# A change to a kernel

A Trainium2 kernel in raw Bass. Each change is traced through the code before it is run; then its result is given, and at the end why.

## The inputs

The reference program's inputs, by name, type and shape:

~~~text
x: float32 [32, 32, 512]
ctx_1024: float32 [32, 257, 512]
mask_BxS2_bf0: bool [32, 257]
L0_xattn_Wq: float32 [512, 1024]
L0_xattn_bq: float32 [1024]
L0_xattn_Wk: float32 [512, 1024]
L0_xattn_bk: float32 [1024]
L0_xattn_Wv: float32 [512, 1024]
L0_xattn_bv: float32 [1024]
L0_xattn_Wo: float32 [1024, 512]
L0_xattn_bo: float32 [512]
L0_attn_w_qkv: float32 [3072, 512]
L0_attn_w_gate: float32 [1024, 512]
L0_attn_w_out: float32 [512, 1024]
L0_ffn_gate_w: float32 [64, 512]
L0_ffn_w_gate: float32 [64, 384, 512]
L0_ffn_w_up: float32 [64, 384, 512]
L0_ffn_w_down: float32 [64, 512, 384]
L1_xattn_Wq: float32 [1024, 512]
L1_xattn_bq: float32 [1024]
L1_xattn_Wk: float32 [1024, 512]
L1_xattn_bk: float32 [1024]
L1_xattn_Wv: float32 [1024, 512]
L1_xattn_bv: float32 [1024]
L1_xattn_Wo: float32 [512, 1024]
L1_xattn_bo: float32 [512]
L1_attn_Wq: float32 [512, 512]
L1_attn_Wk: float32 [512, 512]
L1_attn_Wv: float32 [512, 512]
L1_attn_Wo: float32 [512, 512]
L1_ffn_W_experts: float32 [8, 512, 512]
L1_ffn_b_experts: float32 [8, 512]
L1_ffn_W_router: float32 [8, 512]
L1_ffn_b_router: float32 [8]
~~~

## The kernel

This version passes the check below. Parts that the changes do not touch are left out, as marked.

~~~python
from contextlib import ExitStack, contextmanager
import concourse.bass as bass
from concourse import mybir
F32 = mybir.dt.float32
BF16 = mybir.dt.bfloat16
I32 = mybir.dt.int32
U32 = mybir.dt.uint32
U8 = mybir.dt.uint8
ALU = mybir.AluOpType
ACT = mybir.ActivationFunctionType
AX = mybir.AxisListType
P = 128
B, S, D = 32, 32, 512
TILES = B * S // P
SEQS = P // S
KD = D // P
NCTX = 257
TAIL = NCTX - S
H = 16
DH = 64
HD = H * DH
BANK = 512
EXPERTS, TOPK, CAP, INTER = 64, 8, 128, 384
EXPERTS1, TOPK1 = 8, 2
SLOTS = 4
ROUND = 8
# ... lines 27 to 33 left out
class Count:
    def __init__(self):
        self.n, self.i, self.per = 0, None, 0
    def add(self, k=1):
        self.n += k
    def value(self, back=0):
        n = self.n - back
        return n if self.i is None else self.i * self.per + n
@contextmanager
def rounds(eng, n, per):
    starts = [c.n for c, _ in per]
    with eng.Fori(0, n) as i:
        for c, k in per:
            c.i, c.per = i, k
        yield i
    for (c, k), start in zip(per, starts):
        assert c.n == start + k, (c.n - start, k)
        c.i, c.per, c.n = None, 0, start + k * n
def wait(eng, sem, value):
    if not isinstance(value, int) or value > 0:
        eng.wait_ge(sem, value)
class Counts:
# ... lines 56 to 64 stand in the diff
        self.cross, self.gated, self.rope = cross, gated, rope
        self.width = H * dh
        self.halves = self.width // BANK
        self.chunks = self.width // P
        self.parts = 3 - self.halves
# ... lines 70 to 75 left out
        self.per_proj = self.parts + len(self.early) + len(self.late) + 1
        self.per_tp = 4 + 2 * self.halves + 2
def build(nc, t):
    with ExitStack() as ctx:
        def sb(name, words, dt=F32):
            return ctx.enter_context(nc.sbuf_tensor(name, [P, words], dt))[:, :]
        def sem(name):
            return ctx.enter_context(nc.semaphore(name))
        def carve(buf, base, *sizes):
            for n in sizes:
                assert base + n <= buf.shape[1], (base, n)
                yield buf[:, base:base + n]
                base += n
        x = sb("x", TILES * D)
        arena = sb("arena", 33280)
        work = sb("work", 14464)
        small = sb("small", 1240)
        ident = sb("ident", P)
        psum = ctx.enter_context(nc.psum_tensor("psum", [P, 8 * BANK], F32))[:, :]
        bank = [psum[:, n * BANK:(n + 1) * BANK] for n in range(8)]
        PROJ, SCORE, TP = 0, 2, 6
        W = KD * HD
# ... lines 98 to 101 left out
        wk1, wv1, qp, ut = carve(arena, 0, W, W, KD * H * P, KD * H * P)
        wo1, wq1, bo1 = carve(arena, 24576, W, W, D)
# ... lines 104 to 107 left out
        xn, xnT = carve(work, 0, D, D)
        (ctxh, q, k, v, gate, qT, kT, s, pT, tail0, tail1, rest) = carve(
            work, 2 * D, D, HD, HD, HD, HD, HD, HD, H * P, H * P, KD * TAIL, KD * TAIL, D)
# ... lines 111 to 114 left out
        (logit, prob, sel, ranked, chosen, wsel, wrest, eq, selb, cumb, posm, slotinfo, iota128,
         onehot0, onehot1, xg0, xg1, xgT0, xgT1, gtanh, hid0, hid1, y0, y1,
         stats_all, mv_all, var_all, half_all, root_all, step_all) = carve(
            work, 2 * D, EXPERTS, EXPERTS, EXPERTS, TOPK, TOPK, EXPERTS, EXPERTS, TOPK * EXPERTS,
            EXPERTS // 2, EXPERTS // 2, TILES * EXPERTS, TILES * EXPERTS * INFO // 2, CAP,
            TILES * CAP // 2, TILES * CAP // 2, D, D, D, D, INTER, INTER, INTER, D, D,
            6 * TILES, 2 * TILES, TILES, TILES, TILES, TILES)
        chosen_u = chosen.bitcast(U32)
# ... lines 123 to 133 stand in the diff
            at[0] += n
            assert at[0] <= 1240, at
            return small[:, at[0] - n:at[0]]
        stats, mv, var, half, root, step = some(6), some(2), some(1), some(1), some(1), some(1)
        negmax, total, inv, restp = some(H), some(H), some(H), some(H)
        blockmask, causal, apart = some(P), some(P), some(P)
        keymask = some(TILES * S)
        keymask_u8 = some(TILES * S // 4)
        csum = some(KD * SEQS)
        top, rsum, rinv = some(1), some(1), some(1)
# ... lines 144 to 154 stand in the diff
                                         "k1", "v1", "q1", "o1", "ctx_last", "bias_q1", "bias1", "bo1", "rope", "alibi", "aq1", "ak1", "av1", "ao1",
                                         "tables1", "experts1")}
        s_ctxh, s_tail_used = sem("ctx_head_loaded"), sem("ctx_tail_summed")
        s_tail = [sem("ctx_tail_even_loaded"), sem("ctx_tail_odd_loaded")]
        s_rest = sem("ctx_rest_ready")
        s_ready = sem("small_tables_ready")
        s_xn = sem("xn_ready")
# ... lines 162 to 167 stand in the diff
        s_out = sem("stored")
        s_xn_d, s_x_d, s_x_back = sem("xn_rows_written"), sem("x_rows_written"), [sem("x_tile0_back"), sem("x_back")]
        s_logit, s_exp, s_sel = sem("logits_ready"), sem("routing_exp_ready"), sem("choice_ready")
        s_ew = [sem(f"expert_weights_{j}") for j in range(SLOTS)]
        s_onehot, s_idx, s_slot = sem("onehot_ready"), sem("slots_full"), sem("slots_ready")
        s_gather = [sem("gathered_even"), sem("gathered_odd")]
        s_xgt, s_xgt_free = sem("slots_turned"), sem("slots_turned_taken")
        s_g, s_gu, s_gtanh, s_h = sem("gate_full"), sem("up_full"), sem("expert_tanh_ready"), sem("hidden_ready")
        s_y, s_y_ready = sem("down_full"), sem("down_ready")
# ... lines 177 to 183 stand in the diff
        attn0 = Attention("attn0", DH, {"q": "qkv0", "gate": "gate0", "out": "out0"}, gated=True)
        attn1 = Attention("attn1", D // H, {"q": "aq1", "k": "ak1", "v": "av1", "out": "ao1"}, rope=True)
        weights = {(attn1, "q"): awq1, (attn1, "k"): awk1, (attn1, "v"): awv1, (attn1, "out"): awo1, (xattn0, "q"): wq0, (xattn0, "k"): wk0, (xattn0, "v"): wv0, (xattn0, "rest"): wv0,
                   (xattn0, "out"): wo0, (attn0, "gate"): wgate0, (attn0, "out"): wout0}
        for n, which in enumerate("qkv"):
            weights[attn0, which] = wqkv0[:, n * W:(n + 1) * W]
        def moving(st, which, half_):
# ... lines 191 to 202 stand in the diff
            for j, src in enumerate(pieces):
                done = nc.tensor.transpose(to[:, j * P:(j + 1) * P], src, ident[:, :])
            done.then_inc(s_tp, 1)
            c.tp.add()
        def pe_turn_xn(pe, c, parts, banks=2):
            c.xn.add()
            wait(pe, s_xn, c.xn.value())
            n = KD // parts
            for part in range(parts):
                def emit(to):
                    for j in range(n):
                        at = (part * n + j) * P
                        done = nc.tensor.transpose(to[:, j * P:(j + 1) * P], xn[:, at:at + P], ident[:, :])
                    return done
                pe_project(pe, c, emit, banks)
        def attention_pe(pe, st, c):
            def projections(blocks, first=False):
                for which, half_ in blocks:
# ... lines 221 to 234 left out
                    def emit(to):
                        for j in range(KD):
                            done = nc.tensor.matmul(to, src[:, j * P:(j + 1) * P], w[:, j, :],
                                                    start=(j == 0), stop=(j == KD - 1))
                        return done
                    pe_project(pe, c, emit)
            def turn_probs():
                for g in st.order:
                    c.p.add()
                    wait(pe, s_p, c.p.value())
                    pe_transpose(pe, c, [s[:, (4 * g + j) * P:(4 * g + j + 1) * P] for j in range(4)])
            def first_half(first=False):
# ... lines 247 to 249 left out
                wait(pe, s_proj_free, c.proj.value())
                projections(st.early, first)
            def turn_qk():
                wait(pe, s_proj_free, c.proj.value(len(st.late)))
# ... lines 254 to 257 left out
            def scores(turned):
                wait(pe, s_tp_free, turned)
                for h in range(H):
                    ch, off = divmod(h * st.dh, P)
# ... lines 262 to 267 left out
            def values():
                for m, g in enumerate(st.order):
                    wait(pe, s_tp_free, c.tp.value(3 - m))
                    for n in range(4 * g, 4 * g + 4):
                        at = st.places[n] * st.dh
# ... lines 273 to 275 left out
            def turn_out():
                c.o.add()
                wait(pe, s_o_ready, c.o.value())
                n = st.chunks // 2
                for part in range(2):
                    pe_transpose(pe, c, [o[:, (part * n + j) * P:(part * n + j + 1) * P] for j in range(n)])
            def project_out():
                wait(pe, s_tp_free, c.tp.value())
                w = weights[st, "out"].rearrange("p (k n) -> p k n", k=st.chunks)
                def emit(to):
                    for j in range(st.chunks):
                        done = nc.tensor.matmul(to, oT[:, j * P:(j + 1) * P], w[:, j, :],
                                                start=(j == 0), stop=(j == st.chunks - 1))
                    return done
                pe_project(pe, c, emit)
            first_half(True)
            wait(pe, s_proj_free, c.proj.value(1))
# ... lines 293 to 298 left out
            with rounds(pe, TILES - 1, counts):
# ... lines 300 to 302 left out
                turned = turn_qk()
# ... lines 304 to 310 left out
        def route_pe(pe, c):
            def tile():
                pe_turn_xn(pe, c, 2)
                wait(pe, s_proj_free, c.proj.value())
# ... lines 315 to 324 left out
                wait(pe, s_sel, c.sel.value())
# ... lines 326 to 330 left out
        def experts_pe(pe, c):
            def slots_of(e, r):
# ... lines 333 to 335 left out
                for j in range(TILES):
                    at = ROUND * r + e
# ... lines 338 to 350 left out
            def gate_up(e, r):
                wait(pe, s_ew[e % SLOTS], 32 * r + 16 * (e // SLOTS) + 16)
                wait(pe, s_xgt_free, ROUND * r + e + 1)
                for m in range(2):
                    w = slots[e % SLOTS][:, m * KD * INTER:(m + 1) * KD * INTER]
                    to = bank[e % 2 * 2 + m]
                    for n in range(INTER // P):
                        for j in range(KD):
                            at = j * INTER + n * P
# ... lines 360 to 386 left out
        def cross_pe(pe, c):
            qpv = qp.rearrange("p (c b n) -> p c b n", c=KD, b=SEQS)
            utv = ut.rearrange("p (c h n) -> p c h n", c=KD, h=H)
            def project_q(behind):
                wait(pe, s_proj_free, c.proj.value(behind))
                w = wq1.rearrange("p (k n) -> p k n", k=KD)
                for half_ in range(2):
                    def emit(to):
                        for j in range(KD):
                            done = nc.tensor.matmul(to, xnT[:, j * P:(j + 1) * P], w[:, j, half_ * BANK:(half_ + 1) * BANK],
                                                    start=(j == 0), stop=(j == KD - 1))
                        return done
                    pe_project(pe, c, emit)
            def turn_q():
                for half_ in range(2):
# ... lines 402 to 427 stand in the diff
                for rt in range(4):
                    for j in range(KD):
                        done = nc.tensor.matmul(bank[SCORE + rt][:, 0:NCTX], qpv[:, j, b, rt * P:(rt + 1) * P],
                                                ctxT[b % 2][:, j * NCTX:(j + 1) * NCTX], start=(j == 0), stop=(j == KD - 1))
                    done.then_inc(s_s, 1)
# ... lines 433 to 444 stand in the diff
                            at = kc * D + j * P
                            done = nc.tensor.matmul(to, ctxr[b % 2][:, at:at + P], pT1[:, kc * 4 * P:(kc + 1) * 4 * P],
                                                    start=(kc == 0), stop=(kc == 1))
                        return done
                    pe_project(pe, c, emit)
# ... lines 450 to 471 stand in the diff
                pe_project(pe, c, emit)
# ... lines 473 to 495 stand in the diff
            pe_turn_xn(pe, c, 1)
# ... lines 497 to 508 stand in the diff
        def moe1_pe(pe, c):
            pe.wait_ge(s_w["experts1"], 16 * EXPERTS1)
            pe.wait_ge(s_w["tables1"], 16 * TABLES1)
            wait(pe, s_proj_free, c.proj.value())
            def tile():
                pe_turn_xn(pe, c, 2, 4)
                wait(pe, s_proj_free, c.proj.value())
                def product(w, n):
                    def emit(to):
                        for j in range(KD):
                            done = nc.tensor.matmul(to[:, 0:n], xnT[:, j * P:(j + 1) * P], w[:, j * n:(j + 1) * n],
                                                    start=(j == 0), stop=(j == KD - 1))
                        return done
# ... lines 522 to 526 left out
                wait(pe, s_wmat, c.wmat.value())
                pe_transpose(pe, c, [wmat])
                wait(pe, s_tp_free, c.tp.value())
# ... lines 530 to 551 left out
        def layernorm(dve, i):
# ... lines 553 to 561 left out
            nc.vector.tensor_scalar(xn, xt, mv[:, 0:1], root, ALU.subtract, ALU.mult).then_inc(s_xn, 1)
# ... lines 563 to 573 left out
        def dve_take(dve, c, op, banks=2):
            c.proj.add()
            wait(dve, s_proj, c.proj.value())
            op(bank[PROJ + (c.proj.n - 1) % banks]).then_inc(s_proj_free, 1)
# ... lines 578 to 586 left out
        def attention_dve(dve, st, c):
            def take(blocks, then=lambda n: None):
                for n, (which, half_) in enumerate(blocks):
                    part = slice(half_ * BANK, (half_ + 1) * BANK)
                    def op(src):
                        if which in "qk" and st.rope:
                            to, at = {"q": (q, 0), "k": (k, 2 * D)}[which]
                            cos, sin = rope[:, at:at + D], rope[:, at + D:at + 2 * D]
                            swapped = gate[:, 0:D] if which == "q" else gate[:, D:2 * D]
                            turned = swapped.rearrange("p (n two) -> p n two", two=2)
                            pairs, sins = (a.rearrange("p (n two) -> p n two", two=2) for a in (src, sin))
                            nc.vector.tensor_tensor(to[:, part], src, cos, ALU.mult)
                            for n in range(2):
                                nc.vector.tensor_tensor(turned[:, :, n], pairs[:, :, 1 - n], sins[:, :, n], ALU.mult)
                            dve.drain()
                            return nc.vector.tensor_tensor(to[:, part], to[:, part], swapped, ALU.add)
                        if which == "q":
                            if st.cross:
                                return nc.vector.scalar_tensor_tensor(q[:, part], src, st.dh ** -0.5, bq0[:, part],
                                                                      ALU.mult, ALU.add)
                            return nc.vector.tensor_scalar(q[:, part], src, st.dh ** -0.5, None, ALU.mult)
                        if which == "gate":
                            return nc.vector.tensor_copy(gate[:, part], src)
                        if which == "rest":
                            return nc.vector.scalar_tensor_tensor(vrest[:, part], bv0[:, part], float(TAIL), src,
                                                                  ALU.mult, ALU.add)
                        to = {"k": k, "v": v}[which]
                        if st.cross:
                            return nc.vector.tensor_tensor(to[:, part], src, {"k": bk0, "v": bv0}[which][:, part], ALU.add)
                        return nc.vector.tensor_copy(to[:, part], src)
# ... lines 617 to 621 left out
            def sum_tail(b):
# ... lines 623 to 626 left out
                if b == SEQS - 1:
                    dve.drain()
                    nc.vector.tensor_copy(rest.rearrange("p (c n) -> p c n", n=S),
                                          csum.unsqueeze(2).broadcast_to([P, KD * SEQS, S])).then_inc(s_rest, 1)
            def take_early():
                take(st.early, sum_tail if st.cross else lambda n: None)
            def mask_scores(i):
# ... lines 634 to 639 left out
                for m, g in enumerate(st.order):
                    c.s.add()
                    wait(dve, s_s, c.s.value())
                    part = s[:, 4 * g * P:4 * (g + 1) * P].rearrange("p (h n) -> p h n", h=4)
# ... lines 644 to 727 left out
        def route_dve(dve, c):
            def normalise(i):
                xt = x[:, bass.ds(i * D, D)]
                wait(dve, s_xn_d, i * 16)
                nc.vector.tensor_scalar(xn, xt, mv_all[:, bass.ds(i * 2, 1)], root_all[:, bass.ds(i, 1)],
                                        ALU.subtract, ALU.mult).then_inc(s_xn, 1)
            def choose(i, meanwhile=lambda: None):
# ... lines 735 to 740 left out
                wait(dve, s_exp, c.route.value())
# ... lines 742 to 759 left out
                nc.vector.tensor_copy(selb, sel).then_inc(s_sel, 1)
# ... lines 761 to 783 left out
        def experts_dve(dve, c):
            posv = posm.rearrange("p (t e) -> p t e", t=TILES)
            def ask(e, r):
                wait(dve, s_idx, ROUND * r + e - 1)
                at = ROUND * r + e
# ... lines 789 to 792 left out
                nc.vector.tensor_tensor(onehot[e % 2].rearrange("p (t n) -> p t n", t=TILES),
                                        iota128.unsqueeze(1).broadcast_to([P, TILES, CAP]),
                                        place.broadcast_to([P, TILES, CAP]), ALU.is_equal).then_inc(s_onehot, 1)
# ... lines 796 to 810 left out
            def silu_up(e, r):
# ... lines 812 to 815 left out
                nc.vector.scalar_tensor_tensor(hid[e % 2], gtanh, 0.5, bank[e % 2 * 2 + 1][:, 0:INTER],
                                               ALU.mult, ALU.mult).then_inc(s_h, 1)
            def take_down(e, r):
                wait(dve, s_scatter, 128 * r + 16 * (e - 2) + 16)
                wait(dve, s_y, ROUND * r + e + 1)
                nc.vector.tensor_scalar(y[e % 2], bank[5 + e % 2], wslot[:, e % ROUND:e % ROUND + 1], None,
                                        ALU.mult).then_inc(s_y_ready, 1)
# ... lines 823 to 837 left out
        def cross_dve(dve, c):
            qpv = qp.rearrange("p (c b h n) -> p c b h n", c=KD, b=SEQS, h=H)
            utv = ut.rearrange("p (c h b n) -> p c h b n", c=KD, h=H, b=SEQS)
            def take_q():
                for half_ in range(2):
                    part = slice(half_ * BANK, (half_ + 1) * BANK)
                    dve_take(dve, c, lambda src: nc.vector.scalar_tensor_tensor(
                        q1[:, part], src, DH ** -0.5, bq1[:, part], ALU.mult, ALU.add))
            def keys_bias():
                dve.drain()
                nc.vector.tensor_tensor(qk, q1, bk1, ALU.mult)
                dve.drain()
                nc.vector.tensor_reduce(ctok, qk.rearrange("p (h n) -> p h n", h=H), AX.X, ALU.add)
                dve.drain()
                for b in range(SEQS):
# ... lines 853 to 859 stand in the diff
                for rt in range(4):
                    c.s.add()
                    wait(dve, s_s, c.s.value())
                    nc.vector.tensor_reduce(negmax[:, rt:rt + 1], bank[SCORE + rt][:, 0:NCTX], AX.X, ALU.max, negate=True)
                dve.drain()
                cb = crow[:, b * 4:b * 4 + 4]
# ... lines 866 to 905 stand in the diff
                dve.drain()
# ... lines 907 to 929 stand in the diff
            layernorm(dve, 0)
            dve.wait_ge(s_w["bias_q1"], 16)
            nc.vector.tensor_scalar(bq1, bq1, DH ** -0.5, None, ALU.mult)
            dve.drain()
# ... lines 934 to 949 stand in the diff
            nc.vector.tensor_copy(step, step).then_inc(s_end["xattn1"], 1)
        def moe1_dve(dve, c):
            dve.wait_ge(s_w["tables1"], 16 * TABLES1)
            nc.vector.memset(wmat, 0.0)
            dve.drain()
            def tile(i):
# ... lines 956 to 961 left out
                wait(dve, s_exp, c.route.value())
# ... lines 963 to 988 left out
        def act_take(act, c, to):
            c.tp.add()
            wait(act, s_tp, c.tp.value())
            src = bank[TP + (c.tp.n - 1) % 2]
            nc.scalar.copy(to, src[:, 0:to.free_size()]).then_inc(s_tp_free, 1)
        def attention_act(act, st, c):
# ... lines 995 to 998 left out
            def exps():
                if st.gated:
                    c.gate.add()
                    wait(act, s_gate, c.gate.value())
                    nc.scalar.activation(gate, gate, ACT.Tanh, scale=0.5).then_inc(s_gate_tanh, 1)
                for m, g in enumerate(st.order):
                    c.sm.add()
                    wait(act, s_sm, c.sm.value())
                    if m == 3 and st.cross:
                        nc.scalar.activation(restp, restp, ACT.Exp)
                    for n in range(4 * g, 4 * g + 4):
                        part = s[:, n * P:(n + 1) * P]
                        done = nc.scalar.activation(part, part, ACT.Exp, bias=negmax[:, n:n + 1],
                                                    accum_out=total[:, n:n + 1])
                    done.then_inc(s_p, 1)
# ... lines 1014 to 1032 left out
        def route_act(act, c):
            with rounds(act, TILES, [(c.route, 1)]) as i:
                act.wait_ge(s_xn, i + 2 * TILES + 1)
                act.dma_start(xn_d[bass.ds(i * P, P), :], xn).then_inc(s_xn_d, 16)
                c.route.add()
                wait(act, s_logit, c.route.value())
                nc.scalar.activation(prob, logit, ACT.Exp, bias=top, accum_out=rsum).then_inc(s_exp, 1)
        def experts_act(act, c):
            def turned(e, r):
                wait(act, s_xgt, ROUND * r + e + 1)
                nc.scalar.copy(xgT[e % 2], bank[4]).then_inc(s_xgt_free, 1)
            def tanh(e, r):
                wait(act, s_h, ROUND * r + e)
                wait(act, s_g, ROUND * r + e + 1)
                nc.scalar.activation(gtanh, bank[e % 2 * 2][:, 0:INTER], ACT.Tanh, scale=0.5).then_inc(s_gtanh, 1)
# ... lines 1048 to 1050 left out
            def eight(r, final):
                for e in range(ROUND):
                    if not (final and e >= ROUND - 1):
                        tanh(e + 1, r)
                    if not (final and e >= ROUND - 2):
                        turned(e + 2, r)
            with act.Fori(0, EXPERTS // ROUND - 1) as r:
# ... lines 1058 to 1085 stand in the diff
            def tile():
                c.route.add()
                wait(act, s_logit, c.route.value())
                nc.scalar.activation(prob1, logit1, ACT.Exp, bias=top, accum_out=rsum).then_inc(s_exp, 1)
# ... lines 1090 to 1128 left out
        def _(pool):
# ... lines 1130 to 1132 left out
            pool.wait_ge(s_end["attn0"], 1)
# ... lines 1134 to 1153 left out
            def scatter(e, r):
# ... lines 1155 to 1157 left out
                pool.indirect_dma_start(x_d, bass.IndirectOffsetOnAxis(
                    ap=sidx.bitcast(U32)[:, e % ROUND:e % ROUND + 1], axis=0), y[e % 2], None,
                    bounds_check=B * S - 1, oob_is_err=False, compute_op=ALU.add).then_inc(s_scatter, 16)
# ... lines 1161 to 1174 left out
        def _(sp):
# ... lines 1176 to 1178 left out
            def load_row(to, name, s_):
                sp.dma_start(to, t[name].partition_broadcast(P)).then_inc(s_, 16)
            def load_head(i):
                sp.dma_start(ctxh, t["ctx_head"][bass.ds(i * P, P), :]).then_inc(s_ctxh, 16)
            def load_tail(b, i):
                sp.dma_start(tail[b % 2], t["ctx_tail"][bass.ds((i * SEQS + b) * P, P), :]).then_inc(s_tail[b % 2], 16)
# ... lines 1185 to 1198 left out
            sp.dma_start(keymask_u8.bitcast(U8), t["mask"]).then_inc(s_const, 16)
# ... lines 1200 to 1206 left out
            def load_tile(i, projected):
                for b in range(SEQS):
                    if b == 2:
                        sp.wait_ge(s_proj, projected)
                        load_head(i)
                    sp.wait_ge(s_tail_used, i * SEQS + b - 1)
# ... lines 1213 to 1217 left out
            sp.wait_ge(s_proj, TILES * xattn0.per_proj - len(xattn0.late) - 1)
            load(wgate0, "gate0", KD, s_w["gate0"])
            load(wout0, "out0", HD // P, s_w["out0"])
            sp.wait_ge(s_end["xattn0"], 1)
# ... lines 1222 to 1224 left out
            for j in range(SLOTS):
                if j == 2:
                    sp.wait_ge(s_end["attn0"], 1)
                sp.dma_start(slots[j], t["experts0"][j * P:(j + 1) * P, :]).then_inc(s_ew[j], 16)
            with sp.Fori(1, EXPERTS // SLOTS) as r:
                for j in range(SLOTS):
                    sp.wait_ge(s_y, r * 4 - 3 + j)
                    sp.dma_start(slots[j], t["experts0"][bass.ds((r * SLOTS + j) * P, P), :]).then_inc(s_ew[j], 16)
            sp.wait_ge(s_scatter, 16 * EXPERTS)
# ... lines 1234 to 1249 stand in the diff
                if isinstance(i, int) and b < 2:
                    load_columns(b, i * SEQS + b)
                    load_rows(b, i * SEQS + b)
                    return
                sp.wait_ge(s_s, (i * SEQS + b - 1) * 4 + before_s)
                load_columns(b, i * SEQS + b)
                sp.wait_ge(s_proj, i * CROSS_TILE + before + mixed[b - 2] if b >= 2
                           else (i - 1) * CROSS_TILE + before + mixed[b + 2])
                load_rows(b, i * SEQS + b)
            load_ctx(0, 0)
            load_ctx(1, 0)
            sp.dma_start(x[:, D:].rearrange("p (t d) -> p t d", t=TILES - 1),
# ... lines 1262 to 1281 stand in the diff
            sp.dma_start(alibi, t["alibi"]).then_inc(s_w["alibi"], 16)
            sp.wait_ge(s_end["xattn1"], 1)
            load(awv1, "av1", KD, s_w["av1"])
# ... lines 1285 to 1292 left out
            with sp.Fori(0, TILES) as i:
                sp.wait_ge(s_final, i + 1)
                sp.dma_start(t["out"][bass.ds(i * P, P), :], x[:, bass.ds(i * D, D)]).then_inc(s_out, 16)
            sp.wait_ge(s_out, 16 * TILES)
def kernel(**inputs):
# ... lines 1298 to 1305 left out
    ctxT = ctx.reshape(B, NCTX, KD, P).transpose(0, 3, 2, 1)
# ... lines 1307 to 1312 left out
    arrays = {
# ... lines 1314 to 1316 left out
        "mask": np.repeat(a["mask_BxS2_bf0"][:, :S].reshape(TILES, SEQS, S).transpose(1, 0, 2),
                          S, axis=0).reshape(P, TILES * S),
# ... lines 1319 to 1336 left out
    arrays.update({
# ... lines 1338 to 1340 left out
        "iota128": np.tile(np.arange(CAP, dtype=np.float32), (P, 1)),
        "tokens": np.stack([np.stack([token, np.full(P, j), np.ones(P)], -1) for j in range(TILES)], 1)
        .reshape(P, TILES * 3).astype(np.float32),
# ... lines 1344 to 1350 stand in the diff
        "ao1": transposed(a["L1_attn_Wo"]),
        "rope": np.concatenate([cos * scale, sin * scale, cos, sin], axis=1).astype(np.float32),
        "alibi": alibi.reshape(P, H * P).astype(np.float32),
# ... lines 1354 to 1365 left out
~~~

## The check

Each version is built for the chip and then run in the instruction-level simulator with its race detector on. The run must end, and the outputs must be finite and agree with the reference within bounds. A version can fail by a data race, a semaphore race, a deadlock, NaN or inf, wrong values, a read of memory that it has not written, or a refusal by the build. The simulator fills memory that was never written with NaN and refuses most reads of bytes that still belong to an earlier tile. The race detector takes semaphore waits and drains, with what follows from them, as order. Queue order serves between TensorE's matmuls and transposes, except in the row-tile case below; on another engine it does not order a compute instruction's write after an earlier compute instruction's read, whatever the distance. It also counts as data races, when nothing orders them, two engines on one PSUM bank and 32-partition quadrant, reads included; two matmuls from different row tiles of one tiling mode into one bank and quadrant; and two Pool instructions in which different Q7 cores both read or both write the same 16 partitions, the cores being counted from each operand's start partition. A wait on an engine's compute instruction covers its earlier compute instructions. Most reads of SBUF or PSUM bytes last written under another tensor's name are refused, padding included.

## Change 1, to the kernel above

~~~diff
--- before.py
+++ after.py
@@ -56,9 +56,9 @@
     def __init__(self):
         self.xn, self.proj, self.tp, self.p, self.sm = Count(), Count(), Count(), Count(), Count()
         self.s, self.o, self.rest, self.ctxh = Count(), Count(), Count(), Count()
-        self.gate, self.sel, self.wmat, self.route = Count(), Count(), Count(), Count()
+        self.e, self.gate, self.sel, self.wmat, self.route = Count(), Count(), Count(), Count(), Count()
         self.tail = [Count(), Count()]
-        self.ctxT, self.ctxr, self.vlast = [Count(), Count()], [Count(), Count()], Count()
+        self.ctxT, self.ctxr = [Count(), Count()], [Count(), Count()]
 class Attention:
     def __init__(self, name, dh, loads, cross=False, gated=False, rope=False):
         self.name, self.dh, self.loads = name, dh, loads
@@ -123,11 +123,10 @@
         selb, cumb, slotinfo, tri, ones = (b.bitcast(BF16) for b in (selb, cumb, slotinfo, tri, ones))
         onehot, xg, xgT = [onehot0.bitcast(BF16), onehot1.bitcast(BF16)], [xg0, xg1], [xgT0, xgT1]
         hid, y = [hid0, hid1], [y0, y1]
-        (q1, qT1, o1, p1, pT1, ctxT0, ctxr0, ctxT1, ctxr1, vlast, bq1, bk1, bv1) = carve(
-            work, 2 * D, HD, HD, HD, SEQS * NCTX, 2 * SEQS * P, *[KD * NCTX, 2 * D] * 2, HD, HD, HD, HD)
-        ctxT, ctxr = [ctxT0, ctxT1], [ctxr0, ctxr1]
-        oT1, qk = qT1, o1
-        ctx_last = p1[:, 0:KD * B]
+        (q1, qT1, qk, p1, pT1, ctxT0, ctxr0, ctxT1, ctxr1, plast0, plast1, ctx_last, bq1, bk1, bv1) = carve(
+            work, 2 * D, HD, HD, HD, SEQS * NCTX, 2 * SEQS * P, *[KD * NCTX, 2 * D] * 2, H * S, H * S, KD * B, HD, HD, HD // P)
+        ctxT, ctxr, plast = [ctxT0, ctxT1], [ctxr0, ctxr1], [plast0, plast1]
+        oT1 = qT1
         router1, wmat, wT, bexp, brouter, iota8, logit1, prob1, pick, ranked1, chosen1 = carve(
             work, 2 * D, KD * EXPERTS1, P, P, D, *[EXPERTS1] * 7)
         def some(n, at=[0]):
@@ -144,11 +143,9 @@
         gidx, sidx, wslot = carve(keymask_u8, 2 * H, ROUND, ROUND, ROUND)
         fidx, empty, zero, held = some(1), some(1), some(1), some(1)
         ctok, crow, negc = some(H), some(H), some(SEQS)
-        ends = restp[:, 0:2 * SEQS]
-        tok_ends = keymask_u8[:, 0:2 * H]
+        sums = restp[:, 0:SEQS]
         xn_d = nc.dram_tensor("xn_rows", (B * S, D), F32, kind="Internal").ap()
         x_d = nc.dram_tensor("x_rows", (B * S, D), F32, kind="Internal").ap()
-        vlast_d = nc.dram_tensor("last_values", (B, HD), F32, kind="Internal").ap()
         s_x0, s_x = sem("x_tile0_loaded"), sem("x_loaded")
         s_ident, s_const = sem("identity_loaded"), sem("constants_loaded")
         s_w = {n: sem("loaded_" + n) for n in ("q0", "k0", "v0", "o0", "bias_qk0", "bias_vo0", "qkv0", "gate0", "out0", "tables0", "iota128",
@@ -162,6 +159,7 @@
         s_proj, s_proj_free = sem("projection_full"), sem("projection_taken")
         s_tp, s_tp_free = sem("transposed_full"), sem("transposed_taken")
         s_s, s_sm, s_p = sem("scores_full"), sem("scores_masked"), sem("probs_ready")
+        s_e = sem("exponentials_ready")
         s_o, s_o_ready = sem("output_full"), sem("output_ready")
         s_gate, s_gate_tanh = sem("gate_ready"), sem("gate_tanh_ready")
         s_end = {n: sem("finished_" + n) for n in ("xattn0", "attn0", "moe0", "xattn1", "attn1")}
@@ -177,7 +175,6 @@
         s_scatter = sem("scattered")
         s_ctxT = [sem("ctx_columns_even"), sem("ctx_columns_odd")]
         s_ctxr = [sem("ctx_rows_even"), sem("ctx_rows_odd")]
-        s_vlast_d, s_vlast = sem("last_values_written"), sem("last_values_loaded")
         s_held = sem("held")
         s_wmat, s_final = sem("expert_shares_ready"), sem("tile_final")
         xattn0 = Attention("xattn0", DH, {"q": "q0", "k": "k0", "v": "v0", "out": "o0"}, cross=True)
@@ -191,12 +188,17 @@
             w = weights[st, which].rearrange("p (k n) -> p k n", k=KD)
             return w[:, :, half_ * BANK:(half_ + 1) * BANK]
         block = ctx.enter_context(nc.Block())
-        ROUTE_PROJ, CROSS_PROJ = 4, 3 + H
-        CROSS_TILE = CROSS_PROJ + SEQS * 4 + 3
+        ROUTE_PROJ, CROSS_PROJ = 4, 3 + H // 2
+        CROSS_TILE = CROSS_PROJ + SEQS * KD + 3
+        CROSS_TP = 3 * SEQS + 2 + H // 2
         def pe_project(pe, c, emit, banks=2):
             wait(pe, s_proj_free, c.proj.value(banks - 1))
             emit(bank[PROJ + c.proj.n % banks]).then_inc(s_proj, 1)
             c.proj.add()
+        def pe_project_act(pe, c, emit):
+            wait(pe, s_tp_free, c.tp.value(1))
+            emit(bank[TP + c.tp.n % 2]).then_inc(s_tp, 1)
+            c.tp.add()
         def pe_transpose(pe, c, pieces):
             wait(pe, s_tp_free, c.tp.value(1))
             to = bank[TP + c.tp.n % 2]
@@ -402,26 +404,21 @@
                     wait(pe, s_proj_free, c.proj.value(1 - half_))
                     pe_transpose(pe, c, [q1[:, (half_ * 4 + j) * P:(half_ * 4 + j + 1) * P] for j in range(4)])
             def queries_wk():
-                for h in range(H):
-                    if h % 8 == 0:
-                        wait(pe, s_tp_free, c.tp.value(1 - h // 8))
-                    pair, off = h // 2, h % 2 * DH
-                    def emit(to):
-                        for j in range(KD):
-                            at = pair * D + j * P
+                turned = c.tp.value(1), c.tp.value()
+                for pair in range(H // 2):
+                    if pair % 4 == 0:
+                        wait(pe, s_tp_free, turned[pair // 4])
+                    wait(pe, s_proj_free, c.proj.value(1))
+                    wait(pe, s_tp_free, c.tp.value(1))
+                    for j in range(KD):
+                        at = pair * D + j * P
+                        for off, to in ((0, bank[PROJ + c.proj.n % 2]), (DH, bank[TP + c.tp.n % 2])):
                             done = nc.tensor.matmul(to[:, j * P:(j + 1) * P], wk1[off:off + DH, at:at + P],
                                                     qT1[off:off + DH, pair * P:(pair + 1) * P], start=True, stop=True)
-                        return done
-                    pe_project(pe, c, emit)
-            def last_values():
-                w = wv1.rearrange("p (k n) -> p k n", k=KD)
-                for half_ in range(2):
-                    def emit(to):
-                        for j in range(KD):
-                            done = nc.tensor.matmul(to[0:B, :], ctx_last[:, j * B:(j + 1) * B],
-                                                    w[:, j, half_ * BANK:(half_ + 1) * BANK], start=(j == 0), stop=(j == KD - 1))
-                        return done
-                    pe_project(pe, c, emit)
+                            if j == KD - 1:
+                                done.then_inc(s_tp if off else s_proj, 1)
+                    c.proj.add()
+                    c.tp.add()
             def scores(b):
                 c.ctxT[b % 2].add(16)
                 wait(pe, s_ctxT[b % 2], c.ctxT[b % 2].value())
@@ -433,12 +430,13 @@
             def turn_weights():
                 c.p.add(4)
                 wait(pe, s_p, c.p.value())
+                pe_transpose(pe, c, [p1[:, (rt + 1) * NCTX - 1:(rt + 1) * NCTX].broadcast_to([P, P]) for rt in range(4)])
                 for kc in range(2):
                     pe_transpose(pe, c, [p1[:, rt * NCTX + kc * P:rt * NCTX + (kc + 1) * P] for rt in range(4)])
-            def mix(b):
+            def mix(b, turned):
                 c.ctxr[b % 2].add(16)
                 wait(pe, s_ctxr[b % 2], c.ctxr[b % 2].value())
-                wait(pe, s_tp_free, c.tp.value())
+                wait(pe, s_tp_free, turned)
                 for j in range(KD):
                     def emit(to):
                         for kc in range(2):
@@ -450,22 +448,22 @@
             def out_heads(half_):
                 w = wv1.rearrange("p (k n) -> p k n", k=KD)
                 def emit(to):
-                    for h in range(half_ * 8, half_ * 8 + 8):
+                    for pair in range(half_ * 4, half_ * 4 + 4):
                         for j in range(KD):
-                            done = nc.tensor.matmul(to[:, h % 8 * DH:(h % 8 + 1) * DH], utv[:, j, h, :],
-                                                    w[:, j, h * DH:(h + 1) * DH], start=(j == 0), stop=(j == KD - 1))
+                            for r in range(2):
+                                h = pair * 2 + r
+                                done = nc.tensor.matmul(to[r * DH:(r + 1) * DH, pair % 4 * P:(pair % 4 + 1) * P],
+                                                        w[:, j, h * DH:(h + 1) * DH], utv[:, j, h, :],
+                                                        start=(j == 0), stop=(j == KD - 1))
                     return done
                 pe_project(pe, c, emit)
-            def turn_out():
-                for half_ in range(2):
-                    wait(pe, s_proj_free, c.proj.value(1 - half_))
-                    pe_transpose(pe, c, [o1[:, (half_ * 4 + j) * P:(half_ * 4 + j + 1) * P] for j in range(4)])
             def project_out():
                 w = wo1.rearrange("p (k n) -> p k n", k=HD // P)
+                halves = c.proj.value(1), c.proj.value()
                 def emit(to):
                     for j in range(HD // P):
                         if j % 4 == 0:
-                            wait(pe, s_tp_free, c.tp.value(1 - j // 4))
+                            wait(pe, s_proj_free, halves[j // 4])
                         done = nc.tensor.matmul(to, oT1[:, j * P:(j + 1) * P], w[:, j, :],
                                                 start=(j == 0), stop=(j == HD // P - 1))
                     return done
@@ -473,23 +471,26 @@
             def tile(final):
                 for b in range(SEQS - 1):
                     turn_weights()
+                    turned = c.tp.value()
                     scores(b + 1)
-                    mix(b)
+                    mix(b, turned)
                 turn_weights()
+                turned = c.tp.value()
                 if not final:
                     pe_turn_xn(pe, c, 1)
-                mix(SEQS - 1)
+                mix(SEQS - 1, turned)
+                mixed = c.proj.value()
                 if not final:
                     project_q(KD)
                     turn_q()
                     queries_wk()
-                wait(pe, s_proj_free, c.proj.value(0 if final else 2 + H))
+                wait(pe, s_proj_free, mixed)
                 out_heads(0)
                 if not final:
                     wait(pe, s_proj_free, c.proj.value(1))
+                    wait(pe, s_tp_free, c.tp.value())
                     scores(0)
                 out_heads(1)
-                turn_out()
                 project_out()
             for name in ("q1", "k1", "v1"):
                 pe.wait_ge(s_w[name], 16)
@@ -497,12 +498,11 @@
             project_q(0)
             turn_q()
             queries_wk()
-            pe.wait_ge(s_w["ctx_last"], 16)
-            last_values()
-            wait(pe, s_proj_free, c.proj.value(2))
+            wait(pe, s_proj_free, c.proj.value())
+            wait(pe, s_tp_free, c.tp.value())
             scores(0)
             pe.wait_ge(s_w["o1"], 16)
-            with rounds(pe, TILES - 1, [(c.xn, 1), (c.proj, CROSS_TILE), (c.tp, 4 + 2 * SEQS), (c.p, 4 * SEQS),
+            with rounds(pe, TILES - 1, [(c.xn, 1), (c.proj, CROSS_TILE), (c.tp, CROSS_TP), (c.p, 4 * SEQS),
                                         *[(n, 16 * SEQS // 2) for n in c.ctxT + c.ctxr]]):
                 tile(False)
             tile(True)
@@ -853,7 +853,7 @@
                     for n in range(4):
                         nc.vector.tensor_copy(crow[n * S:(n + 1) * S, b * 4:b * 4 + 4], ctok[b * S:(b + 1) * S, n::4])
             def take_queries():
-                for h in range(H):
+                for h in range(0, H, 2):
                     dve_take(dve, c, lambda src: nc.vector.tensor_copy(
                         qpv[:, :, :, h, :], src.rearrange("p (c b n) -> p c b n", c=KD, b=SEQS)))
             def maxima(b):
@@ -866,40 +866,25 @@
                 nc.vector.tensor_tensor(negc, negmax[:, 0:4], cb, ALU.subtract)
                 dve.drain()
                 nc.vector.tensor_tensor(negc, negc, cb, ALU.add).then_inc(s_sm, 1)
-            def move_ends(b):
-                c.p.add(4)
-                wait(dve, s_p, c.p.value())
-                nc.vector.tensor_copy(ends[:, SEQS:], p1.rearrange("p (r n) -> p r n", r=4)[:, :, NCTX - 1])
-                dve.drain()
-                for n in range(4):
-                    nc.vector.tensor_copy(tok_ends[b * S:(b + 1) * S, n * 8:n * 8 + 8], ends[n * S:(n + 1) * S, :])
-            def take_mix(b):
-                for j in range(KD):
-                    dve_take(dve, c, lambda src: nc.vector.tensor_copy(
-                        utv[:, j, :, b, :], src.rearrange("p (h n) -> p h n", h=H)))
-            def last_share():
-                sums, last = (tok_ends.rearrange("p (n k r) -> p k r n", n=4, k=2)[:, k] for k in range(2))
-                dve.drain()
-                nc.vector.reciprocal(inv.rearrange("p (r n) -> p r n", r=4), sums)
-                dve.drain()
-                nc.vector.tensor_tensor(negmax.rearrange("p (r n) -> p r n", r=4), last,
-                                        inv.rearrange("p (r n) -> p r n", r=4), ALU.mult)
-                dve.drain()
-                c.vlast.add(16)
-                wait(dve, s_vlast, c.vlast.value())
-                vl = vlast.rearrange("p (h n) -> p h n", h=H)
-                nc.vector.tensor_tensor(vl, vl, negmax.unsqueeze(2).broadcast_to([P, H, DH]), ALU.mult)
-                dve.drain()
-                nc.vector.tensor_tensor(vlast, vlast, bv1, ALU.add)
+            def normalise():
+                c.e.add(4)
+                wait(dve, s_e, c.e.value())
+                nc.vector.reciprocal(inv[:, 0:4], sums)
+                dve.drain()
+                for rt in range(4):
+                    part = p1[:, rt * NCTX:(rt + 1) * NCTX]
+                    nc.vector.tensor_scalar(part, part, inv[:, rt:rt + 1], None, ALU.mult).then_inc(s_p, 1)
+            def take_mix(b, i, chunks):
+                for j in chunks:
+                    last = ctx_last[:, bass.ds(i * SEQS + j * B + b, 1)]
+                    dve_take(dve, c, lambda src: nc.vector.scalar_tensor_tensor(
+                        utv[:, j, :, b, :], plast[b % 2].rearrange("p (h n) -> p h n", h=H), last,
+                        src.rearrange("p (h n) -> p h n", h=H), ALU.mult, ALU.add))
             def take_heads(half_):
                 part = slice(half_ * BANK, (half_ + 1) * BANK)
-                weight = inv[:, half_ * 8:half_ * 8 + 8].unsqueeze(2).broadcast_to([P, 8, DH])
-                def op(src):
-                    nc.vector.tensor_tensor(o1[:, part].rearrange("p (h n) -> p h n", h=8),
-                                            src.rearrange("p (h n) -> p h n", h=8), weight, ALU.mult)
-                    dve.drain()
-                    return nc.vector.tensor_tensor(o1[:, part], o1[:, part], vlast[:, part], ALU.add)
-                dve_take(dve, c, op)
+                dve_take(dve, c, lambda src: nc.vector.tensor_tensor(
+                    oT1[:, part].rearrange("p (n c) -> p n c", n=4), src.rearrange("p (n c) -> p n c", n=4),
+                    bv1[:, 4 * half_:4 * half_ + 4].unsqueeze(2).broadcast_to([P, 4, P]), ALU.add))
             def add_to_x(i):
                 xt = x[:, bass.ds(i * D, D)]
                 dve_take(dve, c, lambda src: nc.vector.tensor_tensor(xt, xt, src, ALU.add))
@@ -907,23 +892,23 @@
                 nc.vector.tensor_tensor(xt, xt, bo1, ALU.add)
             def tile(i, final):
                 for b in range(SEQS - 1):
-                    move_ends(b)
                     maxima(b + 1)
-                    take_mix(b)
-                move_ends(SEQS - 1)
+                    take_mix(b, i, (0, 1))
+                    normalise()
+                    take_mix(b, i, (2, 3))
                 if not final:
                     dve_take_xn(dve, c, 1)
-                take_mix(SEQS - 1)
+                take_mix(SEQS - 1, i, range(KD))
                 if not final:
                     take_q()
                     take_queries()
                     keys_bias()
-                last_share()
                 take_heads(0)
                 if not final:
                     maxima(0)
                 take_heads(1)
                 if not final:
+                    normalise()
                     layernorm(dve, (i + 2) % TILES)
                 add_to_x(i)
             dve.wait_ge(s_x_back[0], 16)
@@ -934,16 +919,15 @@
             dve_take_xn(dve, c, 1)
             take_q()
             take_queries()
-            for half_ in range(2):
-                part = slice(half_ * BANK, (half_ + 1) * BANK)
-                dve_take(dve, c, lambda src: nc.vector.tensor_copy(vlast[0:B, part], src[0:B, :]))
             dve.wait_ge(s_w["bias1"], 16 * 2)
             keys_bias()
+            maxima(0)
+            normalise()
             dve.wait_ge(s_x_back[1], 16)
             layernorm(dve, 1)
             dve.wait_ge(s_w["bo1"], 16)
-            maxima(0)
-            with rounds(dve, TILES - 1, [(c.proj, CROSS_TILE), (c.s, 4 * SEQS), (c.p, 4 * SEQS), (c.vlast, 16)]) as i:
+            dve.wait_ge(s_w["ctx_last"], 16)
+            with rounds(dve, TILES - 1, [(c.proj, CROSS_TILE), (c.s, 4 * SEQS), (c.e, 4 * SEQS)]) as i:
                 tile(i, False)
             tile(TILES - 1, True)
             dve.drain()
@@ -1058,28 +1042,36 @@
                 eight(r, False)
             eight(EXPERTS // ROUND - 1, True)
         def cross_act(act, c):
+            qpv = qp.rearrange("p (c b h n) -> p c b h n", c=KD, b=SEQS, h=H)
             def turned(to):
                 for half_ in range(2):
                     act_take(act, c, to[:, half_ * BANK:(half_ + 1) * BANK])
+            def take_queries():
+                for h in range(1, H, 2):
+                    c.tp.add()
+                    wait(act, s_tp, c.tp.value())
+                    src = bank[TP + (c.tp.n - 1) % 2]
+                    nc.scalar.copy(qpv[:, :, :, h, :], src.rearrange("p (c b n) -> p c b n", c=KD, b=SEQS)).then_inc(s_tp_free, 1)
             def exps():
                 c.sm.add()
                 wait(act, s_sm, c.sm.value())
                 for rt in range(4):
                     nc.scalar.activation(p1[:, rt * NCTX:(rt + 1) * NCTX], bank[SCORE + rt][:, 0:NCTX], ACT.Exp,
-                                         bias=negc[:, rt:rt + 1], accum_out=ends[:, rt:rt + 1]).then_inc(s_p, 1)
+                                         bias=negc[:, rt:rt + 1], accum_out=sums[:, rt:rt + 1]).then_inc(s_e, 1)
             def tile(final):
-                for b in range(SEQS - 1):
+                for b in range(SEQS):
+                    act_take(act, c, plast[b % 2])
                     turned(pT1)
-                    exps()
-                turned(pT1)
+                    if b < SEQS - 1:
+                        exps()
                 if not final:
                     turned(qT1)
-                if not final:
+                    take_queries()
                     exps()
-                turned(oT1)
             turned(qT1)
+            take_queries()
             exps()
-            with rounds(act, TILES - 1, [(c.tp, 4 + 2 * SEQS), (c.sm, SEQS)]):
+            with rounds(act, TILES - 1, [(c.tp, CROSS_TP), (c.sm, SEQS)]):
                 tile(False)
             tile(True)
         def moe1_act(act, c):
@@ -1234,16 +1226,14 @@
             sp.dma_start(x[:, 0:D], x_d[0:P, :]).then_inc(s_x_back[0], 16)
             load_row(bq1, "bq1", s_w["bias_q1"])
             sp.dma_start(ctx_last, t["ctx_last"]).then_inc(s_w["ctx_last"], 16)
-            for to, name in ((bk1, "bk1"), (bv1, "bv1")):
-                load_row(to, name, s_w["bias1"])
+            load_row(bk1, "bk1", s_w["bias1"])
+            sp.dma_start(bv1, t["bv1"]).then_inc(s_w["bias1"], 16)
             def load_columns(b, seq):
                 sp.dma_start(ctxT[b % 2], t["ctxT"][bass.ds(seq * P, P), :]).then_inc(s_ctxT[b % 2], 16)
             def load_rows(b, seq):
                 sp.dma_start(ctxr[b % 2].rearrange("p (c d) -> p c d", c=2),
                              t["ctx"][bass.ds(seq, 1), 0:2 * P, :].rearrange("o (c p) d -> (o p) c d", p=P)).then_inc(s_ctxr[b % 2], 16)
-            def load_last(i):
-                sp.dma_start(vlast, vlast_d[bass.ds(i * SEQS, SEQS), :].unsqueeze(1).broadcast_to([SEQS, S, HD])).then_inc(s_vlast, 16)
-            before = TILES * (xattn0.per_proj + attn0.per_proj + ROUTE_PROJ) + CROSS_PROJ + 2
+            before = TILES * (xattn0.per_proj + attn0.per_proj + ROUTE_PROJ) + CROSS_PROJ
             mixed = [KD, 2 * KD, 3 * KD, 4 * KD + 1]
             before_s = TILES * 4 * 2
             def load_ctx(b, i):
@@ -1262,20 +1252,14 @@
                          x_d[P:, :].rearrange("(t p) d -> p t d", p=P)).then_inc(s_x_back[1], 16)
             load(wo1, "o1", HD // P, s_w["o1"])
             load_row(bo1, "bo1", s_w["bo1"])
-            sp.wait_ge(s_proj_free, before)
-            sp.dma_start(vlast_d, vlast[0:B, :]).then_inc(s_vlast_d, 16)
-            sp.wait_ge(s_vlast_d, 16)
-            load_last(0)
             load_ctx(2, 0)
             load_ctx(3, 0)
             with sp.Fori(1, TILES) as i:
                 load_ctx(0, i)
                 load_ctx(1, i)
-                sp.wait_ge(s_proj_free, i * CROSS_TILE + before - 1)
-                load_last(i)
                 load_ctx(2, i)
                 load_ctx(3, i)
-            sp.wait_ge(s_proj, before + (TILES - 1) * CROSS_TILE - 3)
+            sp.wait_ge(s_proj, before + (TILES - 1) * CROSS_TILE - 2)
             load(awq1, "aq1", KD, s_w["aq1"])
             load(awk1, "ak1", KD, s_w["ak1"])
             sp.dma_start(rope, t["rope"]).then_inc(s_w["rope"], 16)
@@ -1344,7 +1328,7 @@
         "tri": (token[:, None] < token[None, :]).astype(bf16), "ones": np.ones((P, P), bf16),
         "q1": transposed(a["L1_xattn_Wq"]), "k1": a["L1_xattn_Wk"], "v1": transposed(a["L1_xattn_Wv"]),
         "o1": transposed(a["L1_xattn_Wo"]),
-        "bq1": a["L1_xattn_bq"], "bk1": a["L1_xattn_bk"], "bv1": a["L1_xattn_bv"], "bo1": a["L1_xattn_bo"],
+        "bq1": a["L1_xattn_bq"], "bk1": a["L1_xattn_bk"], "bv1": a["L1_xattn_bv"].reshape(HD // P, P).T, "bo1": a["L1_xattn_bo"],
         "ctx_last": ctxT[:, :, :, -1].transpose(1, 2, 0).reshape(P, KD * B),
         "ctx": ctx, "ctxT": ctxT.reshape(B * P, KD * NCTX),
         "aq1": transposed(a["L1_attn_Wq"]), "ak1": transposed(a["L1_attn_Wk"]), "av1": transposed(a["L1_attn_Wv"]),
~~~

### Trace

1. The hunks in order.
- Counts gains `e` and loses `vlast`.
- The `work` carve drops `o1` and `vlast`. It gives `qk` and `ctx_last` their own bytes, adds `plast0/1`, and shrinks `bv1` to 8 words.
- `sums` replaces `ends` and `tok_ends`, and the DRAM `vlast_d` goes.
- Semaphore `s_e` is added, and `s_vlast_d` and `s_vlast` are removed.
- CROSS_* constants change, and `pe_project_act` is added but not called in the printed code.
- On PE, `queries_wk` splits heads over PROJ and TP banks, a broadcast transpose is added, `out_heads` writes transposed output, and `turn_out` goes.
- On DVE, `normalise` replaces `move_ends` and `last_share`, and `take_mix` and `take_heads` change.
- On ACT, odd queries and `plast` are taken, and exps raise `s_e`.
- On SP, `bv1` is loaded as [128, 8], the `vlast` traffic goes, and one wait moves from -3 to -2.

2. Space in `work`: 1024 + 3·1024 + 1028 + 1024 + 2·(1028 + 1024) + 2·512 + 128 + 2·1024 + 8 = 13460 words, against 14464. The carve fits with 4016 bytes per partition left.

3. Do the counts balance per round?
- PE proj: 16 mixes, 1 xn, 2 q, 8 query pairs, 2 heads and 1 out make 30. CROSS_TILE = 11 + 16 + 3 = 30.
- PE tp: 4·3 + 2 + 8 = 22 = CROSS_TP.
- DVE proj: 16 + 1 + 2 + 8 + 2 + 1 = 30; `c.s` is 16 and `c.e` is 16.
- ACT tp: 12 + 2 + 8 = 22; `c.sm` is 4.
- 30 and 22 are both even, so bank parity repeats on each trip.

4. Could `queries_wk` put two row tiles into one bank? `((0, bank[PROJ + c.proj.n % 2]), (DH, bank[TP + c.tp.n % 2]))` sends rows 0–63 only to banks 0/1 and rows 64–127 only to 6/7. Reuse waits for `c.proj.value(1)` and `c.tp.value(1)`. Pair 0 waits for the first half of `qT1`, and pair 4 for the second. No conflict arises.

5. `out_heads`: stationary [128, 64] and moving [128, 128] give [64, 128] at partitions 0 or 64.
- Could one `start` erase another open sum? The Trainium skill's PSUM page says a first matmul clears the bits of the bank over the written quadrants only. r=0 owns quadrants 0–1 and r=1 owns 2–3.
- A pair finishes its j=0..3 before the next pair starts; cleared bits leave its data intact.
- Row pair·128 + r·64 + d matches the chunks of `wo1` and `bv1` reshaped (8, 128).T. The layout holds.

6. `plast`: a transpose of a column broadcast to [P, P] gives p[row, 256] on every partition, in (h n) order.
- In `take_mix`, `ctx_last[:, bass.ds(i * SEQS + j * B + b, 1)]` selects j·32 + 4i + b. For i=7, b=3, j=3 that is 127, the last column.
- The instruction has one PSUM input, `src`. Its other tensor and its scalar are in SBUF.
- DVE waits for `s_w["ctx_last"]` before the first use.

7. Can ACT rewrite `plast[0]` at b=2 before `take_mix(0)` finishes? ACT waits for `s_tp`. That transpose waits for `s_p` from the normalise of sequence 2, which stands on DVE in trip b=1, after `take_mix(0, i, (2, 3))`. That closes it. The same chain covers b=3 into the next tile, through the normalise after `take_heads(1)`.

8. `p1`, `sums`, `inv`, `negmax`, `negc`: queue order would not separate a DVE write from an earlier read. The chain is normalise → `s_p` → transpose → `s_tp` → ACT take → exps → `s_e` → the next normalise. Each rewrite sits behind the previous readers. Reciprocal to `tensor_scalar` has a drain.

9. `oT1 = qT1`. `take_heads(0)` waits for `s_proj` of `out_heads(0)`, issued after `queries_wk`, so the reads of qT1 are over. ACT's next `turned(qT1)` waits for transposes issued after `project_out`. The out projection waits for `halves[0]` and `halves[1]`, so both halves are written before use.

10. `scores(0)` in a running tile: `c.proj.value(1)` leaves only `out_heads(0)` outstanding, and `c.tp.value()` covers all odd queries. Both writers of `qp` are waited on. SCORE banks are free because `turn_weights` has waited for `s_p`, which follows exps.

11. SP. `before` loses 2, matching the removed `last_values`. Row waits of before + 4, 8, 12, 17 match the mixes. The -2 wait lands on `out_heads(0)` of tile 6. That covers the last odd-row matmul, which raises `s_tp` and not `s_proj`. No cycle is seen: DVE takes mix chunks 0 and 1, then waits for exps whose inputs are already issued, then takes 2 and 3.

12. Which waits went with the removed blocks? `move_ends` held `c.p.add(4)` and `wait(dve, s_p, c.p.value())` on DVE's own Counts, and the rounds list held `(c.p, 4 * SEQS)`. Both are gone. Nothing printed in the new `cross_dve` advances DVE's `c.p`.
- `s_p` itself still rises 4 per sequence, 16 per tile, 128 over the phase.

13. Did DVE use that count elsewhere? `s_p` rises 4 per tile in xattn0 and attn0, through `done.then_inc(s_p, 1)` for four groups over 8 tiles each, so it stands at 64 when xattn1 begins. In the passing code the first `move_ends` reads `ends`, which ACT has just written. Its wait orders that read only if DVE's `c.p` was already 64; from 0, a wait for 4 would pass at once. So DVE code outside `cross_dve` advances `c.p` by 4 per attention tile. The natural place is `attention_dve`, where softmax totals must be awaited. Its lines 644–727 are left out, so the use is inferred and not read.

14. What follows in attn1 if `attention_dve` does this? `s_p` is 64 + 128 = 192 at its start. DVE's first wait would be for 64 + 4 = 68, where 196 is needed, so it passes at once. On the last tile it asks for 96 and passes too. On that last tile DVE would read `total` while ACT's `accum_out=total[:, n:n + 1]` is still to come: an unordered read and write of SBUF. PE's `c.p` is advanced by `turn_weights` and stays right, so only DVE is out of step. If the 64 was instead a bare padding line, nothing breaks.

15. Weighing. The printed dataflow of xattn1 closes throughout; its riskiest new access, `plast`, is closed by step 7. The remaining fault is the dropped DVE count of `s_p`. The passing code shows that the count was kept across phases, and attn1 would inherit one that is 128 short. The forecast is a data race in attn1 between ACT's exponentials and DVE's use of their totals, with doubt because the DVE attention lines are left out.

Verdict before the run: it fails with a data race (chance of passing: 42 in 100).

### Result

The version failed with a data race.

~~~text
RaceCondition: Single-core race (core 0)
READ(small) without proper synchronization with prior op WRITE(small) which is Activation instruction #1051, but this READ is only synchronized with Activation instructions through #1050.
Prior Instruction I-6469 : ACT Activation wait:S[scores_masked]>=R[Activation_tmp_6466] out=[dt.float32@work_set+7680:[[14464, 128], [1, 128]], dt.float32@small_set+28:[[1240, 128], [1, 1]]] in=[dt.float32@work_set+7680:[[14464, 128], [1, 128]], dt.float32@small_set+12:[[1240, 128], [1, 1]], 1, 0] func=ActivationFunctionType.Exp 
Current Instruction I-5571 : DVE Reciprocal wait:S[probs_ready]>=96 out=[dt.float32@small_set+44:[[1240, 128], [1, 16]]] in=[dt.float32@small_set+28:[[1240, 128], [1, 16]]] 
~~~

## Trying a fix

Steps 12 to 14 found this fault. The message's DVE Reciprocal waits for `probs_ready` >= 96, the last-tile value of step 14, and reads `total` (small word 28) while Activation #1051 writes it. `normalise` must advance DVE's `c.p`, and the rounds list must carry it.

~~~diff
--- before.py
+++ after.py
@@ -869,4 +869,5 @@
             def normalise():
                 c.e.add(4)
+                c.p.add(4)
                 wait(dve, s_e, c.e.value())
                 nc.vector.reciprocal(inv[:, 0:4], sums)
@@ -928,5 +929,5 @@
             dve.wait_ge(s_w["bo1"], 16)
             dve.wait_ge(s_w["ctx_last"], 16)
-            with rounds(dve, TILES - 1, [(c.proj, CROSS_TILE), (c.s, 4 * SEQS), (c.e, 4 * SEQS)]) as i:
+            with rounds(dve, TILES - 1, [(c.proj, CROSS_TILE), (c.s, 4 * SEQS), (c.e, 4 * SEQS), (c.p, 4 * SEQS)]) as i:
                 tile(i, False)
             tile(TILES - 1, True)
~~~

`normalise` runs once before the rounds, four times in each of 7 trips and three times in the last tile. DVE's `c.p` gains 4 + 112 + 12 = 128, so attn1 starts from 192 and its last tile waits for 224. The assertion in `rounds` sees 16 per trip. No instruction or space is added. The remaining risk is a second fault in attn1 or moe1 behind this one, perhaps in left-out lines; a pass is likely. Chance of passing: 90 in 100.

The patched version passed the check.

The run confirms the repair in the check; the patched version was not run on a chip. It cures the fault: later waits on `s_p` in DVE ask for the true count. It gives up nothing, since no wait is added in xattn1. One `c.p.add(4 * SEQS * TILES)` after the last `tile` call in `cross_dve` would serve as well. The attn1 values 192 and 224 rest partly on left-out lines.

## Why change 1 failed

The deciding rule is in the code: a wait for `c.p.value()` on a cumulative semaphore orders what it should only if that engine's own `Count`, when the wait is issued, stands at the total of the increments that the wait must cover. Before the change `move_ends` advanced the count with the wait it needed for `ends`, and the `rounds` entry carried it through the loop.

A chip could give wrong values too (not run): the architecture page says engines run in parallel and synchronize only through semaphores, so stale totals could be inverted.

The trace in hindsight. Steps 12 to 14 decided it, and they hold. The DVE attention lines were left out, so steps 13 and 14 rested on inference. The failing run bears them out: a DVE Reciprocal does wait on this semaphore and read the totals, so the 64 was no bare padding. The patched version changes only the DVE count, and its pass bears out the xattn1 steps as far as the check goes.

To carry over. When a change removes an engine's wait on a cumulative semaphore that others still raise, check that this engine's count still advances by as much as the semaphore rises, in one step or in many, before a later phase waits on it.
